# A change to a kernel

A Trainium2 kernel in raw Bass. Each change is traced through the code before it is run; then its result is given, and at the end why.

## The inputs

From the reference program:

~~~python
kernel_name = 'mk_prb_d1_jaxref_r4_e43d69'
_drawn_inputs = setup_inputs
def setup_inputs(seed: int=0):
    np.random.seed(seed)
    _w = jnp.asarray
    def _L0_attn_setup():
        import jax, jax.numpy as jnp
        import numpy as np
        import math
        D_MODEL = 256
        NUM_HEADS = 16
        D_HEAD = D_MODEL // NUM_HEADS
        N_FREQ = D_HEAD // 2 + 1
        COMPRESSION_RATIO = 0.5
        def _spectral_filter(t, mask):
            tf = jnp.fft.rfft(t, axis=-1)
            tf = tf * mask
            return jnp.fft.irfft(tf, n=t.shape[-1], axis=-1).astype(t.dtype)
        key = jax.random.key(seed)
        k_x, k_qkv, k_out, k_b, k_m = jax.random.split(key, 5)
        B, S = (2, 512)
        x = jax.random.normal(k_x, (B, S, D_MODEL), dtype=jnp.float32)
        w_qkv = jax.random.normal(k_qkv, (D_MODEL, 3 * D_MODEL), dtype=jnp.float32) / math.sqrt(D_MODEL)
        w_out = jax.random.normal(k_out, (D_MODEL, D_MODEL), dtype=jnp.float32) / math.sqrt(D_MODEL)
        b_out = jax.random.normal(k_b, (D_MODEL,), dtype=jnp.float32) * 0.01
        init_logit = math.log(COMPRESSION_RATIO / (1.0 - COMPRESSION_RATIO))
        mask_logits = init_logit + 0.1 * jax.random.normal(k_m, (N_FREQ,), dtype=jnp.float32)
        return {'x': x, 'w_qkv': w_qkv, 'w_out': w_out, 'b_out': b_out, 'mask_logits': mask_logits}
    _L0_attn_in = _L0_attn_setup()
    def _L0_ffn_setup():
        import jax, jax.numpy as jnp
        import numpy as np
        import math
        BETA = 0.9
        THRESHOLD = 1.0
        NUM_STEPS = 5
        ALPHA = 2.0
        @jax.custom_vjp
        def spike_fn(u):
            return (u > 0).astype(u.dtype)
        def _spike_fwd(u):
            return (spike_fn(u), u)
        def _spike_bwd(u, g):
            s = jnp.pi / 2.0 * ALPHA * u
            return (g * (ALPHA / 2.0) / (1.0 + s * s),)
        spike_fn.defvjp(_spike_fwd, _spike_bwd)
        key = jax.random.key(seed)
        k1, k2, k3 = jax.random.split(key, 3)
        n_embd = 256
        x = jax.random.normal(k1, (4, 512, n_embd), dtype=jnp.float32)
        W_fc = jax.random.normal(k2, (4 * n_embd, n_embd), dtype=jnp.float32) / math.sqrt(n_embd)
        W_proj = jax.random.normal(k3, (n_embd, 4 * n_embd), dtype=jnp.float32) / math.sqrt(4 * n_embd)
        return {'x': x, 'W_fc': W_fc, 'W_proj': W_proj}
    _L0_ffn_in = _L0_ffn_setup()
    _d = {'L0_attn_x': _L0_attn_in['x'], 'L0_attn_w_qkv': _L0_attn_in['w_qkv'], 'L0_attn_w_out': _L0_attn_in['w_out'], 'L0_attn_b_out': _L0_attn_in['b_out'], 'L0_attn_mask_logits': _L0_attn_in['mask_logits'], 'L0_ffn_W_fc': _L0_ffn_in['W_fc'], 'L0_ffn_W_proj': _L0_ffn_in['W_proj']}
    _x0 = _d['L0_attn_x']
    _d['L0_attn_x'] = jax.random.normal(jax.random.fold_in(jax.random.key(seed), 1), (2, 2048, 256), dtype=_x0.dtype)
    del _x0
    return _d
def setup_inputs(seed=0):
    import zlib
    import numpy as np
    out = dict(_drawn_inputs(seed))
    spreads = {}
    factors = {'L0_attn_b_out': 7.009, 'L0_attn_mask_logits': 35.705}
    for name, (base, spread) in spreads.items():
        noise = np.random.default_rng([zlib.crc32(name.encode()), seed]).standard_normal(out[name].shape)
        drawn = base * np.exp(spread * noise) if base else spread * noise
        out[name] = jnp.asarray(drawn.astype(out[name].dtype))
    for name, factor in factors.items():
        out[name] = (out[name] * factor).astype(out[name].dtype)
    return out
~~~

## The kernel

This version passes the check below. Parts that the changes do not touch are left out, as marked.

~~~python
from contextlib import ExitStack
import numpy as np
import concourse.bass as bass
from concourse import mybir
P = 128
B, S, D = 2, 2048, 256
H, DH = 16, 16
F = 4 * D
NF = DH // 2 + 1
TOK = B * S
KC = D // P
NT = TOK // P
TB = S // P
BLK = 512
NB = TOK // BLK
KT = BLK // P
QB = 2 * H * DH // P
FC = F // P
HALF = S // 2
ROWS = 4 * DH + 2
UNITS = 2 * TB
STEPS = 2 * TB
LEAD = 8
# ... lines 24 to 36 stand in the diff
EPS = 1e-5
SCALE = float(DH) ** -0.5
F32 = mybir.dt.float32
F32R = mybir.dt.float32r
# ... lines 41 to 44 left out
def build(nc, x, wqk, wv, wout, bout, logits, wfc, wproj, basis, eye, out):
    with ExitStack() as ctx:
        def sb(name, shape, dt=F32):
            return ctx.enter_context(nc.sbuf_tensor(name, shape, dt))
        def sem(name):
            return ctx.enter_context(nc.semaphore(name))
        qk_dram = nc.dram_tensor("qk_scratch", [2, H, 2, DH, TOK], F32, kind="Internal").ap()
        zero_dram = nc.dram_tensor("zero_scratch", [2, S], F32, kind="Internal").ap()
        xnT = sb("xnT", [P, KC, TOK])
# ... lines 54 to 63 stand in the diff
        wproj_sb = sb("wproj_sb", [P, FC, D])
        wout_sb = sb("wout_sb", [P, KC, D])
        bout_sb = sb("bout_sb", [P, D])
        ident = sb("ident", [P, P])
        relu_sb = sb("relu_sb", [P, FC, P])
        hid_sb = sb("hid_sb", [P, FC, P])
        y_sb = sb("y_sb", [P, D])
        lif = sb("lif", [P, 7, D])
        o_sb = sb("o_sb", [P, 2, TB // 2, 32])
        o_scaled = sb("o_scaled", [P, TB // 2, 32])
        o_turned = [sb(f"o_turned{i}", [P, D]) for i in range(2)]
        pmax = sb("pmax", [P, TB, 4])
        nmax = sb("nmax", [P, 8])
        shift = sb("shift", [P, 32])
        shiftT = sb("shiftT", [P, 32])
# ... lines 79 to 93 left out
        at = NF * P
        wqk_raw = early[:, at:at + QB * D].rearrange("p (b d) -> p b d", b=QB)
        at += QB * D
        wqk_sb = early[:, at:at + KC * QB * P].rearrange("p (c e) -> p c e", c=KC)
        at += KC * QB * P
        wv_sb = early[:, at:at + KC * D].rearrange("p (c e) -> p c e", c=KC)
        at += KC * D
        filter_sb = early[:, at:at + P]
        assert at + 2 * P <= NT * D // 2
        filter_acc = [filter_sb, early[:, at + P:at + 2 * P]]
        ends = [xnT[:, t // 4, (t % 4) * KT * D:(t % 4 + 1) * KT * D].rearrange("p (k d) -> p k d", k=KT) for t in range(NB)]
        ring = ctx.enter_context(nc.psum_tensor("ring", [P, 3, HALF], F32))
        banks = ctx.enter_context(nc.psum_tensor("banks", [P, 2, BLK], F32))
        po, misc = banks[:, 0, :], banks[:, 1, :]
        even_slot, max_slot, odd_slot = (ring[:, k, :] for k in range(3))
# ... lines 109 to 121 stand in the diff
        logits_in = sem("logits_in")
        const_in = sem("const_in")
        wfc_in = sem("wfc_in")
        wproj_in = sem("wproj_in")
        late_in = sem("late_in")
        preset = sem("preset")
# ... lines 128 to 143 left out
        lo_done = sem("lo_done")
        stored = [[sem(f"stored{i}_{k}") for k in range(2)] for i in range(QB)]
        v_ready = sem("v_ready")
        v_taken = sem("v_taken")
# ... lines 148 to 155 stand in the diff
        shift_split = sem("shift_split")
        shift_blank = sem("shift_blank")
        shift_turned = sem("shift_turned")
        shift_in = sem("shift_in")
        score_ready = sem("score_ready")
        exp_done = sem("exp_done")
        pv_done = sem("pv_done")
        vst_ready = sem("vst_ready")
        po_taken = sem("po_taken")
        misc_full = sem("misc_full")
        misc_taken = sem("misc_taken")
        den_ready = sem("den_ready")
        normalised = sem("normalised")
        squared = sem("squared")
        lif_step = sem("lif_step")
        lif_done = sem("lif_done")
        o_blank = sem("o_blank")
        out_turned = sem("out_turned")
        out_moved = [[sem(f"out_moved{b}_{half}") for half in range(2)] for b in range(B)]
        end_x = [sem(f"end_x{i}") for i in range(NB)]
# ... lines 176 to 182 left out
        def use(i, k):
            return USES * i + 2 + k
        DOWN, UP_A, UP_B = range(USES)
# ... lines 186 to 189 left out
        def _(sp):
            for k in range(KT):
                sp.dma_start(x_in[:, 0, k, :], x_blocks[0][:, k, :]).then_inc(first_x[k], 16)
            sp.dma_start(filt[:, 0, :], logits.partition_broadcast(P)).then_inc(logits_in, 16)
            sp.dma_start(ident[:], eye).then_inc(ident_in, 16)
            sp.dma_start(basis_sb, basis).then_inc(const_in, 16)
            sp.dma_start(wqk_raw, wqk).then_inc(const_in, 16)
            sp.dma_start(wv_sb, wv.rearrange("(c p) e -> p c e", p=P)).then_inc(const_in, 16)
            sp.dma_start(x_in[:, 1], x_blocks[1]).then_inc(x_landed[1], 16)
            sp.wait_ge(preset, 1)
            for r in range(2):
                for c in range(2):
                    sp.dma_start(zero_dram[r:r + 1, c * HALF:(c + 1) * HALF],
                                 probs[0:1, 3, :]).then_inc(zero_out, 16)
            def store_block(t):
                for w in range(QB):
                    g = w % 2
                    sp.wait_ge(lo_done, QB * t + w + 1 + QK_BANKS)
# ... lines 208 to 242 stand in the diff
                row, col = h * DH % P, b * S + half * HALF
                dst = attnT[row:row + DH, h * DH // P, col:col + HALF].rearrange("e (t j q) -> e t j q", j=4, q=32)
                for j in range(4):
                    src = o_turned[half][32 * j:32 * j + DH, :].rearrange("e (t q) -> e t q", q=32)
                    sp.dma_start(dst[:, :, j, :], src).then_inc(out_moved[b][half], 16)
            def load_first(piece):
                for w in range(QB):
                    for k in range(2):
                        sp.wait_ge(stored[w][k], 32 * (piece + 1))
                cols = slice(piece * HALF, (piece + 1) * HALF)
# ... lines 253 to 302 stand in the diff
            for i in range(1, 2 * (H - 1)):
                head(i // 2, i % 2)
            head(H - 1, 0)
            head(H - 1, 1, last=True)
            move_output(B * H - 1, 1)
            for t in range(NB):
                for part in ((slice(0, KT),) if t < NB - 1 else (slice(0, KT // 2), slice(KT // 2, KT))):
                    sp.wait_ge(end_sum, t + 1 + (part.start > 0))
                    sp.dma_start(out_blocks[t][:, part, :], ends[t][:, part, :]).then_inc(end_out, 16)
            sp.wait_ge(end_out, 16 * (NB + 1))
        @block.gpsimd
        def _(pool):
# ... lines 315 to 327 stand in the diff
            pool.sem_inc(mx_taken, 2)
            pool.sem_inc(exp_done, 2)
            pool.sem_inc(pv_done, PS)
            pool.sem_inc(squared, 2)
            for free in (v_taken, lif_done):
                pool.sem_inc(free, 1)
            with pool.Fori(0, NB // 2) as n:
                for p in range(2):
                    t = 2 * n + p
                    pool.wait_ge(xb_ready, t + 1)
                    pool.tensor_copy(xnT[:, :, bass.ds(t * BLK, BLK)], xb[:, p]).then_inc(xnt_copied, 1)
            def stage_v(h, b, after):
                pool.wait_ge(pv_done, after)
                pool.tensor_copy(vst[b][:, :, 0:DH],
                                 v_all[:, b * TB:(b + 1) * TB, bass.ds(h * DH, DH)]).then_inc(vst_ready, 1)
            pool.wait_ge(v_taken, NB + 1)
# ... lines 344 to 346 left out
            def square(tile, part, k):
                c = slice(part * FC // 2, (part + 1) * FC // 2)
                pool.wait_ge(misc_taken, use(tile - 1, k) + 1)
                pool.tensor_tensor(hid_sb[:, c], relu_sb[:, c], relu_sb[:, c], ALU.mult).then_inc(squared, 1)
            square(0, 0, UP_A)
            def head(h, b, last=False):
                i = 2 * h + b
                if not last:
                    stage_v(h + b, 1 - b, STEPS * i + PS)
                square(i, 1, UP_B)
                n = LIF_LINKS * i
                pool.wait_ge(misc_taken, use(i, DOWN) + 1)
                pool.tensor_tensor(acc, zeros, zeros, ALU.add)
                pool.tensor_scalar(spks[0], y_sb[:], 1.0, None, ALU.is_gt)
                pool.tensor_scalar(decayed, y_sb[:], BETA, None, ALU.mult).then_inc(lif_step, 1)
                for step in range(1, SPIKES):
                    pool.wait_ge(lif_step, n + 1)
                    pool.tensor_tensor(upd, decayed, y_sb[:], ALU.add).then_inc(lif_step, 1)
                    pool.wait_ge(lif_step, n + 2)
                    pool.tensor_tensor(mem, upd, spks[(step + 1) % 2], ALU.subtract).then_inc(lif_step, 1)
                    pool.wait_ge(lif_step, n + 3)
                    pool.tensor_tensor(acc, acc, spks[(step + 1) % 2], ALU.add).then_inc(lif_step, 1)
                    pool.tensor_scalar(spks[step % 2], mem, 1.0, None, ALU.is_gt)
                    pool.tensor_scalar(decayed, mem, BETA, None, ALU.mult).then_inc(lif_step, 1)
                    n += 4
                pool.wait_ge(lif_step, n + 1)
                pool.tensor_tensor(acc, acc, spks[(SPIKES - 1) % 2], ALU.add).then_inc(lif_step, 1)
                pool.wait_ge(lif_step, n + 2)
                pool.tensor_tensor(carrier[:, 1:2], zeros[:, 0:1], zeros[:, 0:1], ALU.add)
                pool.tensor_copy(counts[:, bass.ds(i, 1), :].rearrange("p a d -> p (a d)"), acc).then_inc(lif_done, 1)
                if not last:
                    square(i + 1, 0, UP_A)
# ... lines 379 to 384 left out
        def _(act):
# ... lines 386 to 431 left out
            def exponentials(g, s):
                act.wait_ge(score_ready, g + 1)
                act.wait_ge(pv_done, g + 1)
                act.activation(probs[:, s % PS, :], score_slot(g), ACT.Exp, scale=SCALE).then_inc(exp_done, 1)
            def take_up(tile, part, k):
                act.wait_ge(misc_full, use(tile - 1, k) + 1)
                act.wait_ge(squared, 2 * tile + part + 1)
                act.activation(relu_sb[:, part * FC // 2:(part + 1) * FC // 2, :],
                               misc.rearrange("p (f t) -> p f t", f=FC // 2), ACT.Relu).then_inc(misc_taken, 1)
            def head(h, b, last=False):
                i = 2 * h + b
                for s in range(FIRST, STEPS + FIRST):
                    if s == 10:
                        take_up(i, 1, UP_B)
                    if s == 26:
                        act.wait_ge(misc_full, use(i, DOWN) + 1)
                        act.wait_ge(lif_done, i + 1)
                        act.activation(y_sb[:], misc[:, 0:D], ACT.Copy).then_inc(misc_taken, 1)
                    if s == 34 and not last:
                        take_up(i + 1, 0, UP_A)
                    if s < STEPS or not last:
                        exponentials(STEPS * i + s, s)
            act.wait_ge(xnt_copied, NB + 2)
            for s in range(FIRST):
                if s in (2, 3):
                    act.wait_ge(stored[s - 2][0], 32 * (NB // 2))
                if s == 4:
                    for w in (2, 3):
                        act.wait_ge(stored[w][0], 32 * (NB // 2))
# ... lines 461 to 468 left out
        def _(pe):
            def transpose_block(t, p):
                pe.wait_ge(ln_done, t + 1)
                for c in range(KC):
                    for k in range(KT):
                        mm = pe.transpose(even_slot[:, c * BLK + k * P:c * BLK + (k + 1) * P],
                                          x_norm[:, p, k, c * P:(c + 1) * P], ident[:])
                mm.then_inc(tr_done, 1)
            def fold_filter():
                pe.wait_ge(filt_dve, NF + 2)
                for w in range(QB):
                    for c in range(KC):
                        mm = pe.matmul(max_slot[:, c * BLK + w * P:c * BLK + (w + 1) * P],
                                       wqk_raw[:, w, c * P:(c + 1) * P], filter_acc[(NF - 1) % 2],
                                       start=True, stop=True)
                mm.then_inc(fold_done, 1)
            def first_max(n):
# ... lines 486 to 496 stand in the diff
                for w in range(QB):
                    pe.wait_ge(lo_done, QB * t + w + 1)
                    for c in range(KC):
                        mm = pe.matmul(qk_psum(w), wqk_sb[:, c, w * P:(w + 1) * P], xb[:, p, c, :],
                                       start=(c == 0), stop=(c == KC - 1))
                        if c == KC - 1:
                            mm.then_inc(qk_ready, 1)
                        if n is not None:
                            first_max(n + 2 * w + c)
            def project_v(t, p, n=None, tiles=range(KT)):
                pe.wait_ge(v_taken, t + 1)
                for k in tiles:
                    for c in range(KC):
                        mm = pe.matmul(odd_slot[:, k * D:(k + 1) * D], xb[:, p, c, k * P:(k + 1) * P], wv_sb[:, c, :],
                                       start=(c == 0), stop=(c == KC - 1))
                        if k == KT - 1 and c == KC - 1:
                            mm.then_inc(v_ready, 1)
# ... lines 514 to 518 left out
            pe.wait_ge(preset, 2)
            for n in range(WARM):
                pe.matmul(max_slot[:, 0:D], lif[:, 4, 0:P], lif[:, 4, :], start=True, stop=True)
# ... lines 522 to 528 left out
            pe.wait_ge(fold_taken, 1)
            for t in range(NB):
                project_qk(t, t % 2, TB * (t - 5) if t > 4 else None)
                if t < NB - 1:
# ... lines 533 to 552 stand in the diff
                pe.wait_ge(exp_done, g + 1 + 2)
                for j in range(4):
                    mm = pe.matmul(po[32 * j:32 * (j + 1), half * D:(half + 1) * D], vst[b][:, kt, :],
                                   quarters[:, j], start=(kt == 0), stop=(kt == TB - 1))
# ... lines 557 to 670 stand in the diff
            head(H - 1, 0)
            head(H - 1, 1, last=True)
            pe.wait_ge(late_in, 32)
            for t in range(NB):
                pe.wait_ge(out_moved[t * BLK // S][t * BLK % S // HALF], 64 * H)
                if t >= 3:
                    pe.wait_ge(end_sum, t - 2)
                for k in range(KT):
                    tok = t * BLK + k * P
                    for c in range(KC):
                        mm = pe.matmul(proj_end[t % 3][:, k, :], attnT[:, c, tok:tok + P], wout_sb[:, c, :],
                                       start=(c == 0), stop=(c == KC - 1))
                    if t == NB - 1 and k == KT // 2 - 1:
                        mm.then_inc(end_proj, 1)
                mm.then_inc(end_proj, 1)
        @block.vector
        def _(dve):
            LN_LINKS = 7
            def block_stats(t):
# ... lines 690 to 692 left out
                for k in range(KT):
                    if t == 0:
                        dve.wait_ge(first_x[k], 16)
                    last = dve.bn_stats(stats[:, k, :], x_in[:, p, k, :])
                last.then_inc(ln_step, 1)
                dve.wait_ge(ln_step, base + 1)
                dve.memset(carrier[:, 0:1], 0.0)
                for k in range(KT):
                    last = dve.bn_aggr(meanvar[:, k, :], stats[:, k, :])
                last.then_inc(ln_step, 1)
# ... lines 703 to 716 left out
            def block_scale(t):
# ... lines 718 to 720 left out
                for k in range(KT):
                    last = dve.tensor_scalar(x_norm[:, p, k, :], x_in[:, p, k, :], meanvar[:, k, 0:1],
                                             rstd[:, 4, k:k + 1], ALU.subtract, ALU.mult)
                last.then_inc(ln_done, 1)
# ... lines 725 to 741 left out
                        dve.scalar_tensor_tensor(out=to, in0=basis_sb[:, f, :], scalar=gate, in1=filter_acc[1 - f % 2],
                                                 op0=ALU.mult, op1=ALU.add).then_inc(filt_dve, 1)
            def first_max(n):
                tile, chunk = first_part(n)
# ... lines 746 to 755 stand in the diff
                dve.tensor_tensor(hilo[t % 2][w][:, 1, :].bitcast(F32R), qk_psum(w), hilo[t % 2][w][:, 0, :],
                                  ALU.subtract).then_inc(lo_done, 1)
            def split_shift(link, n, half, chunks=None):
                if link == 0:
                    dve.wait_ge(mx_taken, chunks + 2)
                    dve.tensor_reduce(nmax[:], pmax[:, half * 8:half * 8 + 8, :], AX, ALU.max,
# ... lines 762 to 766 left out
                    dve.wait_ge(max_step, 2 * n + 2)
                    dve.tensor_tensor(shift[:, 8:16].bitcast(F32R), nmax[:], shift[:, 0:8],
                                      ALU.subtract).then_inc(shift_split, 1)
# ... lines 770 to 776 stand in the diff
            dve.memset(o_scaled[:, :, DH:32], 0.0).then_inc(o_blank, 1)
            dve.memset(shift[:, 16:32], 0.0).then_inc(shift_blank, 1)
            normalise(0)
            build_filter()
            normalise(1)
            for t in range(NB):
                if t == NB - 1:
                    for link in range(4):
                        split_shift(link, 0, 0, 2 * TB)
                for w in range(QB):
                    if t > 4:
                        for n in range(2):
                            first_max(TB * (t - 5) + 2 * w + n)
# ... lines 790 to 799 left out
            def take_output(h, b, half):
                n = 2 * (2 * h + b) + half
                dve.wait_ge(pv_done, (n + 1) * TB + PS)
                dve.transpose(o_sb[:, half, :, :].rearrange("p t e -> p (t e)"),
                              po[:, half * D:(half + 1) * D]).then_inc(po_taken, 1)
            def normalise_output(h, b, half):
                n = 2 * (2 * h + b) + half
                dve.wait_ge(po_taken, n + 1)
                dve.reciprocal(rden[:], o_sb[:, half, :, DH]).then_inc(den_ready, 1)
# ... lines 809 to 813 left out
                if n >= 2:
                    past = n // 2 - 1
                    dve.wait_ge(out_moved[past % 2][half], 64 * (past // 2 + 1))
                else:
                    dve.wait_ge(o_blank, 1)
                dve.transpose(o_turned[half][:], o_scaled[:, :, :].rearrange("p t e -> p (t e)")).then_inc(out_turned, 1)
# ... lines 820 to 823 left out
            def end_base_of(t):
                dve.wait_ge(end_bias, t + 1)
                dve.wait_ge(lif_done, min(4 * t + 5, NT + 1))
                dve.scalar_tensor_tensor(out=ends[t], in0=counts[:, t * KT:(t + 1) * KT, :], scalar=1.0 / SPIKES,
                                         in1=ends[t], op0=ALU.mult, op1=ALU.add).then_inc(end_base, 1)
            for s in range(FIRST):
                unit_max(s, s)
            def head(h, b, last=False):
                i = 2 * h + b
                for s in range(FIRST, STEPS + FIRST):
                    g = STEPS * i + s
                    if s == TB + LAG:
                        take_output(h, b, 0)
                    if s == STEPS + LAG:
                        take_output(h, b, 1)
                    for half, start in ((1, LEAD), (0, LEAD + TB)):
                        if s == start and (half or not last):
                            for link in range(4):
                                split_shift(link, 2 * i + 2 - half, half, FIRST_MAX + g)
                    if s < LEAD or not last:
                        unit_max(g, s)
                    if s == TB + LAG + 1:
                        normalise_output(h, b, 0)
                    if last and s == TB + LAG + 1:
                        dve.wait_ge(late_in, 32)
                        for t in range(NB):
                            end_bias_of(t)
                        for t in range(2):
                            end_base_of(t)
                    if s == STEPS + LAG + 1:
                        normalise_output(h, b, 1)
# ... lines 855 to 869 left out
    one = np.zeros((NF, DH, DH))
    for f in range(NF):
        weight = 1.0 if f in (0, DH // 2) else 2.0
        one[f] = weight / DH * np.cos(2 * np.pi * f * (e[:, None] - e[None, :]) / DH)
# ... lines 874 to 877 left out
def kernel(L0_attn_x, L0_attn_w_qkv, L0_attn_w_out, L0_attn_b_out, L0_attn_mask_logits, L0_ffn_W_fc, L0_ffn_W_proj):
# ... lines 879 to 896 left out
    args = {
        name: nc.dram_tensor(name, a.shape, mybir.dt.from_np(a.dtype), kind="ExternalInput").ap()
# ... lines 899 to 904 left out
~~~

## The check

Each version is built for the chip and then run in the instruction-level simulator with its race detector on. The run must end, and the outputs must be finite and agree with the reference within bounds. A version can fail by a data race, a semaphore race, a deadlock, NaN or inf, wrong values, a read of memory that it has not written, or a refusal by the build. The simulator fills memory that was never written with NaN and refuses most reads of bytes that still belong to an earlier tile. The race detector takes semaphore waits and drains, with what follows from them, as order. Queue order serves between TensorE's matmuls and transposes, except in the row-tile case below; on another engine it does not order a compute instruction's write after an earlier compute instruction's read, whatever the distance. It also counts as data races, when nothing orders them, two engines on one PSUM bank and 32-partition quadrant, reads included; two matmuls from different row tiles of one tiling mode into one bank and quadrant; and two Pool instructions in which different Q7 cores both read or both write the same 16 partitions, the cores being counted from each operand's start partition. A wait on an engine's compute instruction covers its earlier compute instructions. Most reads of SBUF or PSUM bytes last written under another tensor's name are refused, padding included.

## Change 1, to the kernel above

~~~diff
--- before.py
+++ after.py
@@ -24,13 +24,15 @@
 FIRST_MAX = 2 * (UNITS - LEAD)
 ALONE = STEPS * (B * H - 1) + LEAD
 LAG = 2
+PRESETS = 9
 WARM = 10
 FIRST = 6
 PS = 4
 QK_BANKS = 2
 PIECE = 6 * 16
 USES = 3
-STACK = 6 * 16
+STACK = 12 * 16
+SHIFT = 8 * 16
 SIDE = 4 * DH
 SPIKES = 5
 BETA = 0.9
@@ -54,10 +56,10 @@
         v_all = sb("v_all", [P, NT, D])
         attnT = sb("attnT", [P, KC, TOK])
         counts = sb("counts", [P, NT, D], BF16)
-        qst = [sb(f"qst{i}", [ROWS, S], F32R) for i in range(2)]
-        kst = [sb(f"kst{i}", [ROWS, S], F32R) for i in range(2)]
-        qup = sb("qup", [P, S], F32R)
-        kup = [sb(f"kup{i}", [P, HALF], F32R) for i in range(2)]
+        qst = [sb(f"qst{i}", [P, S], F32R) for i in range(2)]
+        kst = [sb(f"kst{i}", [P, S], F32R) for i in range(2)]
+        shift_rows = sb("shift_rows", [P, S], F32R)
+        ones = sb("ones", [P, P], F32R)
         probs = sb("probs", [P, PS, HALF])
         vst = [sb(f"vst{i}", [P, TB, 32]) for i in range(2)]
         wfc_sb = sb("wfc_sb", [P, KC, F])
@@ -109,13 +111,16 @@
         def first_part(n):
             if n < 2 * TB:
                 return n % TB // 2, n // TB * 2 + n % 2
-            return n // 4, n % 4
+            return TB // 2 + (n - 2 * TB) // 2, n % 2
         def score_slot(g):
             if g >= ALONE:
                 return ring[:, (2 * ALONE + g - ALONE) % 3, :]
-            return ring[:, (4 * (g // 2) + g % 2) % 3, :]
+            return ring[:, (4 * (g // 2) + 1 + g % 2) % 3, :]
         def unit_slot(g):
-            return ring[:, (4 * (g // 2) + 2 + g % 2) % 3, :]
+            return ring[:, (4 * (g // 2) + 3 * (g % 2)) % 3, :]
+        def unit_of(s):
+            turn, at = divmod((s - LEAD) % UNITS, TB)
+            return turn * TB // 2 + at % (TB // 2), at // (TB // 2)
         mx = max_slot.rearrange("p (c e) -> p c e", c=2)
         proj_end = [ring[:, k, :].rearrange("p (k d) -> p k d", k=KT) for k in range(3)]
         ident_in = sem("ident_in")
@@ -148,8 +153,7 @@
         first_in = [sem(f"first_in{i}") for i in range(2)]
         stack_in = [sem(f"stack_in{i}") for i in range(2)]
         blank_in = sem("blank_in")
-        qup_in = [sem(f"qup_in{i}") for i in range(2)]
-        kup_in = [sem(f"kup_in{i}") for i in range(2)]
+        second_in = [sem(f"second_in{i}") for i in range(2)]
         mx_ready = sem("mx_ready")
         mx_taken = sem("mx_taken")
         max_step = sem("max_step")
@@ -208,35 +212,24 @@
                     for part in range(2):
                         dst = qk_dram[w // 2, g * 8:(g + 1) * 8, part, :, t * BLK:(t + 1) * BLK]
                         sp.dma_start(dst, hilo[t % 2][w][:, part, :]).then_inc(stored[w][t % 2], 16)
-            def load_stack(h, b):
-                tok = slice(b * S, (b + 1) * S)
-                for part in range(2):
+            def load_stack(h, b, cols, landed):
+                tok = slice(b * S + cols.start, b * S + cols.stop)
+                for side in range(2):
+                    for part in range(2):
+                        for dup in range(2):
+                            r = side * SIDE + (2 * part + dup) * DH
+                            sp.dma_start(qst[b][r:r + DH, cols].bitcast(F32), qk_dram[0, h, part, :, tok]).then_inc(landed, 16)
                     for dup in range(2):
-                        r = (2 * part + dup) * DH
-                        sp.dma_start(qst[b][r:r + DH, :].bitcast(F32), qk_dram[0, h, part, :, tok]).then_inc(stack_in[b], 16)
-                for dup in range(2):
-                    r = dup * 2 * DH
-                    src = qk_dram[1, h, :, :, tok].rearrange("r d t -> (r d) t")
-                    sp.dma_start(kst[b][r:r + 2 * DH, :].bitcast(F32), src).then_inc(stack_in[b], 16)
-            def load_upper_keys(h, b):
-                for dup in range(2):
-                    r = SIDE + dup * 2 * DH
-                    src = qk_dram[1, h, :, :, b * S:(b + 1) * S].rearrange("r d (u c e) -> (r d) u c e", u=2, c=2)
-                    sp.dma_start(kup[b][r:r + 2 * DH, :].rearrange("p (u e) -> p u e", u=2).bitcast(F32),
-                                 src[:, :, 1, :]).then_inc(kup_in[b], 16)
-            def load_upper_queries(h, b, half):
-                cols = slice(half * HALF, (half + 1) * HALF)
-                for part in range(2):
-                    for dup in range(2):
-                        r = SIDE + (2 * part + dup) * DH
-                        src = qk_dram[0, h, part, :, b * S + half * HALF:b * S + (half + 1) * HALF]
-                        sp.dma_start(qup[r:r + DH, cols].bitcast(F32), src).then_inc(qup_in[half], 16)
-            def store_shift(n, b, half):
+                        r = side * SIDE + dup * 2 * DH
+                        sp.dma_start(kst[b][r:r + 2 * DH, cols].bitcast(F32),
+                                     qk_dram[1, h, :, :, tok].rearrange("r d t -> (r d) t")).then_inc(landed, 16)
+            def store_shift(n, half):
                 sp.wait_ge(shift_turned, n + 1)
                 cols = slice(half * HALF, (half + 1) * HALF)
-                dst = qst[b][4 * DH:ROWS, cols].rearrange("r (t j q) -> r t j q", j=4, q=32)
-                for j in range(4):
-                    sp.dma_start(dst[:, :, j, :].bitcast(F32), shiftT[32 * j:32 * j + 16, :]).then_inc(shift_in, 16)
+                for side in range(2):
+                    dst = shift_rows[side * SIDE:side * SIDE + 2, cols].rearrange("r (t j q) -> r t j q", j=4, q=32)
+                    for j in range(4):
+                        sp.dma_start(dst[:, :, j, :].bitcast(F32), shiftT[32 * j:32 * j + 16, :]).then_inc(shift_in, 16)
             def move_output(i, half):
                 n, h, b = 2 * i + half, i // 2, i % 2
                 sp.wait_ge(out_turned, n + 1)
@@ -253,50 +246,50 @@
                 for part in range(2):
                     for dup in range(2):
                         r = (2 * part + dup) * DH
-                        sp.dma_start(qst[0][r:r + DH, cols].bitcast(F32), qk_dram[0, 0, part, :, cols]).then_inc(first_in[piece], 16)
+                        sp.dma_start(qst[1][r:r + DH, cols].bitcast(F32), qk_dram[0, 0, part, :, cols]).then_inc(first_in[piece], 16)
                 for dup in range(2):
                     r = dup * 2 * DH
-                    sp.dma_start(kst[0][r:r + 2 * DH, cols].bitcast(F32),
+                    sp.dma_start(kst[1][r:r + 2 * DH, cols].bitcast(F32),
                                  qk_dram[1, 0, :, :, cols].rearrange("r d t -> (r d) t")).then_inc(first_in[piece], 16)
             for t in range(NB):
                 store_block(t)
                 if t == 2:
                     sp.wait_ge(zero_out, 64)
-                    sp.dma_start(qst[0][4 * DH:ROWS, :].bitcast(F32), zero_dram).then_inc(blank_in, 16)
+                    sp.dma_start(qst[1][4 * DH:ROWS, :].bitcast(F32), zero_dram).then_inc(blank_in, 16)
                     load_first(0)
                 if t == 4:
                     load_first(1)
                 if t == 5:
+                    load_stack(0, 0, slice(0, S), stack_in[0])
                     sp.dma_start(wfc_sb[:], wfc.rearrange("(c p) e -> p c e", p=P)).then_inc(wfc_in, 16)
                     sp.dma_start(wproj_sb[:], wproj.rearrange("(c p) e -> p c e", p=P)).then_inc(wproj_in, 16)
                 if t == NB - 2:
-                    load_upper_keys(0, 0)
-                    load_upper_queries(0, 0, 1)
-                    store_shift(0, 0, 0)
+                    sp.wait_ge(preset, PRESETS)
+                    store_shift(0, 0)
+            sp.wait_ge(mx_ready, FIRST_MAX)
+            for w in range(QB):
+                sp.wait_ge(stored[w][0], 32 * 3)
+                sp.wait_ge(stored[w][1], 32 * 3)
+            load_stack(0, 1, slice(0, HALF), second_in[0])
             for w in range(QB):
                 for k in range(2):
                     sp.wait_ge(stored[w][k], 32 * (NB // 2))
+            load_stack(0, 1, slice(HALF, S), second_in[1])
             def head(h, b, last=False):
                 i = 2 * h + b
-                if not last:
-                    if i:
-                        sp.wait_ge(exp_done, STEPS * i + 2)
-                    load_stack(h + b, 1 - b)
-                    load_upper_keys(h + b, 1 - b)
-                    load_upper_queries(h + b, 1 - b, 0)
+                if i and not last:
+                    sp.wait_ge(exp_done, STEPS * i + 2)
+                    load_stack(h + b, 1 - b, slice(0, S), stack_in[1 - b])
                 if i:
                     move_output(i - 1, 1)
-                store_shift(2 * i + 1, b, 1)
-                if not last:
-                    sp.wait_ge(mx_ready, FIRST_MAX + STEPS * i + LEAD)
-                    load_upper_queries(h + b, 1 - b, 1)
-                else:
+                store_shift(2 * i + 1, 1)
+                if last:
                     sp.wait_ge(misc_full, use(i - 1, UP_B) + 1)
                     for t in range(NB):
                         sp.dma_start(ends[t], x_blocks[t]).then_inc(end_x[t], 16)
                 move_output(i, 0)
                 if not last:
-                    store_shift(2 * i + 2, 1 - b, 0)
+                    store_shift(2 * i + 2, 0)
             head(0, 0)
             sp.dma_start(wout_sb[:], wout.rearrange("(c p) e -> p c e", p=P)).then_inc(late_in, 16)
             sp.dma_start(bout_sb[:], bout.partition_broadcast(P)).then_inc(late_in, 16)
@@ -315,13 +308,17 @@
             pool.memset(probs[0:1, 3, :], 0.0).then_inc(preset, 1)
             pool.wait_ge(preset, 1)
             pool.memset(lif[:, 4, :], 0.0).then_inc(preset, 1)
+            pool.wait_ge(preset, 2)
+            pool.memset(kst[1][4 * DH:ROWS, :].bitcast(F32), 1.0).then_inc(preset, 1)
             for i in range(2):
-                pool.wait_ge(preset, 2 + 3 * i)
-                pool.memset(kst[i][4 * DH:ROWS, :].bitcast(F32), 1.0).then_inc(preset, 1)
-                pool.wait_ge(preset, 3 + 3 * i)
+                pool.wait_ge(preset, 3 + 2 * i)
                 pool.memset(vst[i][:, :, DH:DH + 1], 1.0).then_inc(preset, 1)
-                pool.wait_ge(preset, 4 + 3 * i)
+                pool.wait_ge(preset, 4 + 2 * i)
                 pool.memset(vst[i][:, :, DH + 1:32], 0.0).then_inc(preset, 1)
+            pool.wait_ge(preset, 7)
+            pool.memset(ones[:, :].bitcast(F32), 1.0).then_inc(preset, 1)
+            pool.wait_ge(preset, 8)
+            pool.memset(shift_rows[:, :].bitcast(F32), 0.0).then_inc(preset, 1)
             pool.sem_inc(tr_done, 2)
             pool.sem_inc(xnt_copied, 2)
             pool.sem_inc(lo_done, QK_BANKS)
@@ -486,11 +483,11 @@
                 (tile, chunk), c = first_part(n), n % 2
                 pe.wait_ge(mx_taken, n + 1)
                 if n == 0:
-                    pe.wait_ge(preset, 8)
+                    pe.wait_ge(preset, PRESETS)
                     pe.wait_ge(blank_in, 16)
                 if n in (0, TB):
                     pe.wait_ge(first_in[n // TB], PIECE)
-                pe.matmul(mx[:, c, :], qst[0][:, tile * P:(tile + 1) * P], kst[0][:, chunk * BLK:(chunk + 1) * BLK],
+                pe.matmul(mx[:, c, :], qst[1][0:ROWS, tile * P:(tile + 1) * P], kst[1][0:ROWS, chunk * BLK:(chunk + 1) * BLK],
                           start=True, stop=True).then_inc(mx_ready, 1)
             def project_qk(t, p, n=None):
                 pe.wait_ge(xb_ready, t + 1)
@@ -533,20 +530,27 @@
                     next_transpose(t + 1, (t + 1) % 2)
                 if t:
                     project_v(t, t % 2, TB * (t - 5) + 8 if t > 4 else None)
-            def maxima(g, unit, b):
-                tile, part = unit // 2, unit % 2
+            def rows_of(side):
+                return slice(side * SIDE, (side + 1) * SIDE)
+            def maxima(g, s, b):
+                tile, part = unit_of(s)
                 slot, toks = unit_slot(g), slice(tile * P, (tile + 1) * P)
-                pe.matmul(slot[:, 0:BLK], qst[b][0:SIDE, toks], kst[b][0:SIDE, 2 * part * BLK:(2 * part + 1) * BLK],
-                          start=True, stop=True)
-                pe.matmul(slot[:, BLK:2 * BLK], qup[SIDE:2 * SIDE, toks], kup[b][SIDE:2 * SIDE, part * BLK:(part + 1) * BLK],
-                          start=True, stop=True).then_inc(mx_ready, 1)
-            def scores(g, s, b):
+                for c in range(2):
+                    key = (2 * part + c) * BLK
+                    mm = pe.matmul(slot[:, c * BLK:(c + 1) * BLK], qst[b][rows_of(c), toks],
+                                   kst[b][rows_of(c), key:key + BLK], start=True, stop=True)
+                mm.then_inc(mx_ready, 1)
+            def scores(g, s, b, side, c):
                 half, kt = s // TB, s % TB
-                for c in range(2):
-                    q = half * HALF + c * BLK
-                    mm = pe.matmul(score_slot(g)[:, c * BLK:(c + 1) * BLK], kst[b][:, kt * P:(kt + 1) * P],
-                                   qst[b][:, q:q + BLK], start=True, stop=True)
-                mm.then_inc(score_ready, 1)
+                q = half * HALF + c * BLK
+                pe.matmul(score_slot(g)[:, c * BLK:(c + 1) * BLK], kst[b][rows_of(side), kt * P:(kt + 1) * P],
+                          qst[b][rows_of(side), q:q + BLK], start=True, stop=False)
+            def shifted(g, s, side, c):
+                q = s // TB * HALF + c * BLK
+                mm = pe.matmul(score_slot(g)[:, c * BLK:(c + 1) * BLK], ones[rows_of(side), :],
+                               shift_rows[rows_of(side), q:q + BLK], start=False, stop=True)
+                if c == 1:
+                    mm.then_inc(score_ready, 1)
             def times_v(g, s, b):
                 half, kt = s // TB, s % TB
                 quarters = probs[:, s % PS, :].rearrange("p (t j q) -> p j t q", j=4, q=32)
@@ -557,114 +561,148 @@
                 mm.then_inc(pv_done, 1)
             def taken(g):
                 return FIRST_MAX + 2 + g + 1
-            def pair(h, b, s, last=False, beside=lambda: None):
+            def score_free(x):
+                if x == 0:
+                    pe.wait_ge(mx_taken, FIRST_MAX + 2)
+                elif x == 1:
+                    pe.wait_ge(v_taken, NB + 1)
+                elif x == ALONE + 2:
+                    pe.wait_ge(mx_taken, taken(x - 3))
+                elif x > ALONE + 2:
+                    pe.wait_ge(exp_done, x)
+                elif x >= ALONE:
+                    pe.wait_ge(exp_done, x + 1)
+                elif x % 2:
+                    pe.wait_ge(mx_taken, taken(x - 2))
+                else:
+                    pe.wait_ge(exp_done, x + 2)
+            def pair(h, b, s, last=False, share=None, between=None):
                 i = 2 * h + b
                 g = STEPS * i + s
                 ahead = s < LEAD or not last
                 mb = b if s < LEAD else 1 - b
                 sb_ = b if s < STEPS else 1 - b
                 scored = s < STEPS or not last
-                if s == LEAD and ahead:
-                    pe.wait_ge(stack_in[mb], STACK * (h + 1))
-                    pe.wait_ge(kup_in[mb], 32 * (h + 1 + b))
-                    pe.wait_ge(qup_in[0], 64 * (i + 1))
-                if s == LEAD + TB and ahead:
-                    pe.wait_ge(qup_in[1], 64 * (i + 2))
+                even, odd = s % STEPS, (s + 1) % STEPS
+                if ahead:
+                    if g == 0:
+                        pe.wait_ge(stack_in[0], STACK)
+                    else:
+                        pe.wait_ge(exp_done, g + 1)
+                    if s == LEAD and i:
+                        pe.wait_ge(stack_in[mb], STACK * (h + 2 * b))
+                    if s == LEAD and i == 0:
+                        pe.wait_ge(second_in[0], STACK)
+                    if s == LEAD + TB // 2 and i == 0:
+                        pe.wait_ge(second_in[1], STACK)
+                    maxima(g, s, mb)
                 if scored:
                     if s % STEPS == 0:
-                        pe.wait_ge(shift_in, 64 * (2 * i + (3 if s else 1)))
+                        pe.wait_ge(shift_in, SHIFT * (2 * i + (3 if s else 1)))
                     if s == TB:
-                        pe.wait_ge(shift_in, 64 * (2 * i + 2))
-                    for x in (g, g + 1):
-                        if x == 1:
-                            pe.wait_ge(mx_taken, FIRST_MAX + 2)
-                        elif x >= ALONE + 3:
-                            pe.wait_ge(exp_done, x)
-                        elif x > ALONE or x % 2:
-                            pe.wait_ge(mx_taken, taken(x - 3))
-                        elif x:
-                            pe.wait_ge(exp_done, x + 2)
-                        scores(x, x % STEPS, sb_)
-                beside()
+                        pe.wait_ge(shift_in, SHIFT * (2 * i + 2))
+                    score_free(g)
+                    if share:
+                        scores(g, even, sb_, 0, 0)
+                        share(1, 0)
+                        scores(g, even, sb_, 0, 1)
+                        share(1, 1)
+                        shifted(g, even, 0, 0)
+                        score_free(g + 1)
+                        scores(g + 1, odd, sb_, 1, 0)
+                        shifted(g, even, 0, 1)
+                        scores(g + 1, odd, sb_, 1, 1)
+                        share(0, 0)
+                        shifted(g + 1, odd, 1, 0)
+                        share(0, 1)
+                        shifted(g + 1, odd, 1, 1)
+                    else:
+                        scores(g, even, sb_, 0, 0)
+                        score_free(g + 1)
+                        scores(g + 1, odd, sb_, 1, 0)
+                        for c in range(2):
+                            if c:
+                                scores(g, even, sb_, 0, 1)
+                                scores(g + 1, odd, sb_, 1, 1)
+                        for c in range(2):
+                            shifted(g, even, 0, c)
+                            shifted(g + 1, odd, 1, c)
+                if between:
+                    between()
                 if ahead:
-                    if g == 0:
-                        pe.wait_ge(v_taken, NB + 1)
-                        pe.wait_ge(kup_in[0], 32)
-                        pe.wait_ge(qup_in[1], 64)
-                    else:
-                        pe.wait_ge(mx_taken, taken(g - 1))
-                    maxima(g, (s - LEAD) % UNITS, mb)
-                if ahead:
-                    pe.wait_ge(exp_done, g + 3)
-                    maxima(g + 1, (s + 1 - LEAD) % UNITS, mb)
+                    pe.wait_ge(mx_taken, taken(g))
+                    maxima(g + 1, s + 1, mb)
                 for v in (s - LAG, s - LAG + 1):
                     if v >= 0 and (v < STEPS or not last):
                         if v % TB == 0:
                             pe.wait_ge(po_taken, 2 * i + v // TB)
                             pe.wait_ge(vst_ready, i + 1 + v // STEPS)
                         times_v(STEPS * i + v, v % STEPS, b if v < STEPS else 1 - b)
-            def up(tile, f):
+            def up(tile, f, side, c):
+                return pe.matmul(misc[:, (f % 4) * P:(f % 4 + 1) * P], wfc_sb[rows_of(side), c, f * P:(f + 1) * P],
+                                 xnT[rows_of(side), c, tile * P:(tile + 1) * P],
+                                 start=(side == 1 and c == 0), stop=(side == 0 and c == KC - 1))
+            def down(f, side):
+                return pe.matmul(misc[:, 0:D], hid_sb[rows_of(side), f, :], wproj_sb[rows_of(side), f, :],
+                                 start=(f == 0 and side == 1), stop=(f == FC - 1 and side == 0))
+            def head(h, b, last=False):
+                i = 2 * h + b
+                def share(s, side, c):
+                    opens, ends = (side, c) == (1, 0), (side, c) == (0, 1)
+                    if s == 6:
+                        up(i, 6, side, c)
+                    if s == 8:
+                        mm = up(i, 7, side, c)
+                        if ends:
+                            mm.then_inc(misc_full, 1)
+                    if s == 10 and opens:
+                        pe.wait_ge(misc_taken, use(i, DOWN))
+                        pe.wait_ge(squared, 2 * i + 3)
+                        if i == 0:
+                            pe.wait_ge(wproj_in, 16)
+                    if s == 18 and opens:
+                        pe.wait_ge(squared, 2 * i + 4)
+                    if 10 <= s < 24 and c == 0:
+                        down((s - 10) // 2, side)
+                    if s == 24 and c == 0:
+                        mm = down(7, side)
+                        if side == 0:
+                            mm.then_inc(misc_full, 1)
+                    if s == 26 and opens:
+                        pe.wait_ge(misc_taken, use(i, UP_A))
+                    if s in (26, 28, 30):
+                        up(i + 1, (s - 26) // 2, side, c)
+                    if s == 32:
+                        mm = up(i + 1, 3, side, c)
+                        if ends:
+                            mm.then_inc(misc_full, 1)
+                    if s == 34 and opens:
+                        pe.wait_ge(misc_taken, use(i, UP_B))
+                    if s in (34, 36):
+                        up(i + 1, (s - 26) // 2, side, c)
+                for s in range(FIRST, STEPS + FIRST, 2):
+                    pair(h, b, s, last, (lambda side, c: share(s, side, c)) if s <= 24 or not last else None)
+            def up_whole(tile, f):
                 for c in range(KC):
                     mm = pe.matmul(misc[:, (f % 4) * P:(f % 4 + 1) * P], wfc_sb[:, c, f * P:(f + 1) * P],
                                    xnT[:, c, tile * P:(tile + 1) * P], start=(c == 0), stop=(c == KC - 1))
                 return mm
-            def down(f):
-                return pe.matmul(misc[:, 0:D], hid_sb[:, f, :], wproj_sb[:, f, :],
-                                 start=(f == 0), stop=(f == FC - 1))
-            def head(h, b, last=False):
-                i = 2 * h + b
-                def beside(s):
-                    if s == 6:
-                        up(i, 6)
-                    if s == 8:
-                        up(i, 7).then_inc(misc_full, 1)
-                    if s == 10:
-                        pe.wait_ge(misc_taken, use(i, DOWN))
-                        pe.wait_ge(squared, 2 * i + 3)
-                        if i == 0:
-                            pe.wait_ge(wproj_in, 16)
-                        down(0)
-                    if s in (12, 14, 16):
-                        down((s - 10) // 2)
-                    if s == 18:
-                        pe.wait_ge(squared, 2 * i + 4)
-                        down(4)
-                    if s in (20, 22):
-                        down((s - 10) // 2)
-                    if s == 24:
-                        down(7).then_inc(misc_full, 1)
-                    if last:
-                        return
-                    if s == 26:
-                        pe.wait_ge(misc_taken, use(i, UP_A))
-                        up(i + 1, 0)
-                    if s in (28, 30):
-                        up(i + 1, (s - 26) // 2)
-                    if s == 32:
-                        up(i + 1, 3).then_inc(misc_full, 1)
-                    if s == 34:
-                        pe.wait_ge(misc_taken, use(i, UP_B))
-                        up(i + 1, 4)
-                    if s == 36:
-                        up(i + 1, 5)
-                for s in range(FIRST, STEPS + FIRST, 2):
-                    pair(h, b, s, last, lambda: beside(s))
             pe.wait_ge(wfc_in, 16)
             pe.wait_ge(xnt_copied, NB + 2)
             def first_up(s):
                 if s == 0:
                     pe.wait_ge(lo_done, QB * NB + QK_BANKS)
-                    up(0, 0)
-                    up(0, 1)
+                    up_whole(0, 0)
+                    up_whole(0, 1)
                 if s == 2:
-                    up(0, 2)
-                    up(0, 3).then_inc(misc_full, 1)
+                    up_whole(0, 2)
+                    up_whole(0, 3).then_inc(misc_full, 1)
                 if s == 4:
                     pe.wait_ge(misc_taken, use(-1, UP_B))
-                    up(0, 4)
-                    up(0, 5)
+                    up_whole(0, 4)
+                    up_whole(0, 5)
             for s in range(0, FIRST, 2):
-                pair(0, 0, s, beside=lambda: first_up(s))
+                pair(0, 0, s, between=lambda: first_up(s))
             for h in range(H - 1):
                 for b in range(B):
                     head(h, b)
@@ -746,10 +784,9 @@
                 dve.wait_ge(mx_ready, n + 1)
                 dve.tensor_reduce(pmax[:, tile, chunk:chunk + 1], mx[:, n % 2, :], AX, ALU.max).then_inc(mx_taken, 1)
             def unit_max(g, s):
-                unit = (s - LEAD) % UNITS
-                tile, first = unit // 2, 2 * (unit % 2)
+                tile, part = unit_of(s)
                 dve.wait_ge(mx_ready, FIRST_MAX + g + 1)
-                dve.tensor_reduce(pmax[:, tile, first:first + 2],
+                dve.tensor_reduce(pmax[:, tile, 2 * part:2 * part + 2],
                                   unit_slot(g).rearrange("p (c e) -> p c e", c=2), AX, ALU.max).then_inc(mx_taken, 1)
             def low_part(t, w):
                 dve.wait_ge(hi_ready, QB * t + w + 1)
@@ -770,7 +807,7 @@
                 if link == 3:
                     dve.wait_ge(shift_split, n + 1)
                     if n:
-                        dve.wait_ge(shift_in, 64 * n)
+                        dve.wait_ge(shift_in, SHIFT * n)
                     else:
                         dve.wait_ge(shift_blank, 1)
                     dve.transpose(shiftT[:], shift[:]).then_inc(shift_turned, 1)
~~~

### Trace

1. The hunks, in order.
- Constants: PRESETS=9, STACK=192, SHIFT=128.
- Buffers: qst/kst get 128 rows; qup/kup go; `shift_rows` and `ones` come.
- `first_part`, `score_slot`, `unit_slot` and `unit_of` are renumbered.
- Semaphores: qup_in/kup_in go, `second_in` comes.
- SP: stacks are loaded on two sides, shifts go to `shift_rows`, and the first maxima use qst[1]/kst[1].
- Pool: the presets are re-chained.
- PE: `first_max` operands, 64-row maxima and scores, a separate shift matmul, new waits, and the feed-forward matmuls cut into two row halves by `share`.
- DVE: `unit_max` indices and the SHIFT factor.

2. Presets. The increments are probs 1, lif 2, kst[1] 3, vst 4 to 7, ones 8, shift_rows 9. The Pool waits are 1, 2, 3, 4, 5, 6, 7, 8. SP waits for PRESETS before `store_shift(0, 0)`, so no shift is overwritten by the memset. Rows 2 to 63 and 66 to 127 of shift_rows are zero, so `ones` times them adds only the two shift rows.

3. Do the maxima cover every tile and chunk? For n=0..15, `first_part` gives tiles 0-7, chunks 0-1. For 16..31 it gives tiles 0-7, chunks 2-3, and for 32..47 tiles 8-15, chunks 0-1. At s=0, (0-8)%32=24, so turn 1, at=8, tile 8, part 1; s=7 gives tile 15, part 1. At s=8 the sequence begins at tile 0, part 0; by s=23 tiles 0-7 are complete, and half 0 splits at s=24. The coverage is complete and in time.

4. Stack counts. `load_stack` issues 2*(4+2)=12 DMAs, 192=STACK. Head (h,0) with h>0 waits stack_in[1] at h; head (h,1) waits stack_in[0] at h+2, which counts the initial load and h+1 others. For i=0, second_in[0] is waited at s=8 and second_in[1] at s=16, where part 1 first reads keys 1024 onward. The reload of qst[1] waits `mx_ready, FIRST_MAX`=48, after all first maxima. The half load waits stored 96 on both parities, so blocks 4 and 5 are in DRAM. Later loads wait exp_done 32i+2, which covers the previous head's scores.

5. Shift rows. Eight DMAs per shift give 128. Half 0 is rewritten in head i after the DVE has read unit s=23, issued on PE after the reads at s<16; half 1 is rewritten after s=7, past the old head's reads. PE waits for 2i+2 at s=16 and 2i+3 at s=32. Both the write-after-read and the read-after-write are covered.

6. Slots. With u=g//2, both maxima take slot u%3, scores take u+1 and u+2. At g=0 the slots are 0, 1, 2; score 0 waits mx_taken 50 and score 1 waits v_taken 9. At g=10 (u=5) maxima(10) reuses score 8's slot and waits exp_done 11, which is exp 8 plus the two preset counts. Score 10 takes score 9's slot, waiting 12. Score 11 takes maxima(9)'s slot, waiting taken(9). At ALONE=1000 the score slots are 2, 0, 1, 2; the waits 1001, 1002, taken(999), 1003 match the former occupants. No slot is reused early.

7. Row tiles in the ring. A slot changes row side from maxima c=0/c=1 to scores of side 0 or side 1. Each change passes through an ACT or DVE read and a PE wait, listed in step 6. Inside one score bank, `scores` and `shifted` use the same side, so the accumulation stays in one row tile. These close.

8. Row tiles in misc. `up` and `down` are now K=64 matmuls at partitions 0 or 64, accumulating both sides into the same columns of `misc`:
`start=(side == 1 and c == 0), stop=(side == 0 and c == KC - 1)`.
At s=6 the trace is: scores side 0; share(1,0) into misc from rows 64-127; scores side 0; share(1,1) into misc from rows 64-127; shifted side 0; score_free(7); scores side 1; shifted side 0; scores side 1; share(0,0) into misc from rows 0-63; shifted side 1; share(0,1).

Is share(1,1) ordered before share(0,0)? They are two row tiles of the same 64-row mode, both M=128, into the one misc bank and all four quadrants. The only wait between them is `score_free(g + 1)`, for x=7 `pe.wait_ge(mx_taken, taken(x - 2))`. That concerns maxima(5), issued in the previous pair, and says nothing of share(1,1). No semaphore is incremented by share(1,1): `misc_full` is raised only on the side 0, c=1 matmul at s=8, s=24 and s=32.

9. Could queue order close it? The check names row tiles as the exception to TensorE queue order. The Trainium skill (PSUM) says different row tiles may not access one bank at the same time and that software must synchronize them. The Trainium skill (TensorE) does say that matmuls start and complete in program order, and four ring matmuls lie between. On silicon that distance may keep the two apart. It is still no semaphore or drain, and the check's stated order for differing row tiles has neither distance nor intermediate matmuls in it. The same pattern recurs at s=8, for `down(f, 1)` then `down(f, 0)` at s=10 to 24, and for the next tile's `up` at s=26 to 36. No line closes the question; the finding is an unordered pair in one PSUM bank.

10. Waits around share. At s=10 PE waits misc_taken and squared; ACT reaches take_up at s=10 after exp 9, whose score came in pair 8, so no cycle. At s=26 the DOWN use was filled in pair 24. In the last head share stops after s=24, matching the single remaining DOWN. take_output at s=18 waits for step 15, issued in pair 16, before PE waits taken at s=18. No deadlock shows.

11. Operands. Both operands of each split matmul start at the same partition, 0 or 64. The values are unchanged: four hi/lo products, the shift added by accumulation, and the feed-forward sums in another order.

12. Weighing. Slots, counts, presets and deadlock all hold. The one place without a closing line is the misc bank, written by both row tiles, first met at s=6 of the first head, and not dependent on schedule since nothing orders the pair. The doubt is whether the detector takes the same-side ring matmuls between as order. The forecast is a data race in the misc bank.

Verdict before the run: it fails with a data race (chance of passing: 42 in 100).

### Result

The version failed with a data race.

~~~text
PsumBankConflict: PSUM bank conflict (core 0): PE WRITE(banks) and the earlier PE WRITE(banks) both use PSUM bank 7, partitions 0-31, and nothing orders them: the earlier instruction is PE instruction #328 and engine PE is only synchronized with PE instructions through #314. PSUM collision: two Tensor Engine matmuls from different row tiles (stationary operands at SBUF partitions 64 and 0, tiling mode 64x128) write the same PSUM bank quadrant (partitions 0-127 and 0-127) without ordering. The PE array runs different row tiles of one tiling mode concurrently; on trn2 this is NRT error 1004 (PSUM_COLLISION) at 4 or more fp32 columns per matmul and silently wrong sums at 1-2 columns.
Prior Instruction I-7132 :  PE Matmult out=[dt.float32@banks_set+768:[[1024, 128], [1, 128]]] in=[dt.float32@xnT_set+528384:[[8192, 64], [1, 128]], dt.float32@wfc_sb_set+132864:[[2048, 64], [1, 128]]] start_tensor_calc=False stop_tensor_calc=False tile_size=(64, 128) tile_position=(64, 0) 
Current Instruction I-7138 :  PE Matmult out=[dt.float32@banks_set+768:[[1024, 128], [1, 128]]] in=[dt.float32@xnT_set:[[8192, 64], [1, 128]], dt.float32@wfc_sb_set+768:[[2048, 64], [1, 128]]] start_tensor_calc=False stop_tensor_calc=False tile_size=(64, 128) tile_position=(0, 0) 
~~~

## Trying a fix

Step 8 found this fault. PE instruction #328 is `share(1, 1)`, stationary partition 64; the later write, partition 0, is `share(0, 0)`, both in bank 7 (`misc`), with PE synchronized only through #314. In the last head the return to side 1 is also open, at s=8 and s=12 to 24.

~~~diff
--- before.py
+++ after.py
@@ -605,4 +605,5 @@
                     if share:
                         scores(g, even, sb_, 0, 0)
+                        pe.wait_ge(score_ready, g)
                         share(1, 0)
                         scores(g, even, sb_, 0, 1)
@@ -613,4 +614,5 @@
                         shifted(g, even, 0, 1)
                         scores(g + 1, odd, sb_, 1, 1)
+                        pe.wait_ge(score_ready, g + 1)
                         share(0, 0)
                         shifted(g + 1, odd, 1, 0)
~~~

`shifted(g, even, 0, 1)` raises `score_ready` to g+1 after `share(1, 1)`, so the second wait orders side 1 before side 0. Count g comes from the previous pair's last `shifted`, after its `share(0, 1)`, so the first wait orders the return. Both counts come from matmuls already issued, so neither wait can deadlock, and later increments follow the waits. The main risk is a separate fault in the rest of the large change that the early stop hid. Chance of passing: 77 in 100.

The patched version passed the check.

The pass confirms that the pair reported is now ordered. The patch cures the fault with real semaphore order; the patched version was not run on a chip. It gives up any overlap of `share(0, 0)` with `shifted(g, even, 0, 1)`, and keeps the split. The wait for `score_ready` at g, before `share(1, 0)`, was not tested alone; outside the last head, `exp_done` already gives that order.

## Why change 1 failed

The check exempts different row tiles of one tiling mode that write one PSUM bank and quadrant from TensorE queue order, whatever matmuls lie between. Before the change, `up` and `down` used all 128 rows in one matmul, so no second row tile wrote `misc`. On a chip it is unclear: the PSUM page records error 1004 for row tiles, but the TensorE page says matmuls start and complete in program order, and this spacing was not run.

The trace in hindsight. Step 8 decided it: it named both matmuls, the pair s=6 and the wait that does not help. One detail in it is false: "`misc_full` is raised only on the side 0, c=1 matmul at s=8, s=24 and s=32". At s=24 it is raised by `down(7, side)` under `c == 0` with side 0. The finding stands, since side 1 still raises nothing. Step 1 lists `unit_of` among the renumbered functions, but the change adds it; nothing rests on that. The run of the change settles the doubt of step 12: intervening matmuls are not order for the check. The trace did not examine the return from side 0 to the next pair's side 1, which the patched version orders as well.

To carry over. When matmuls from different row tiles of one tiling mode write one PSUM bank and quadrant, accumulating or not, look for a semaphore wait or a drain, or an order that follows from one, between the last write of one row tile and the first of the other, in both directions, including across loop trips.
